# A change to a kernel

A Trainium2 kernel in raw Bass. Each change is traced through the code before it is run; then its result is given, and at the end why.

## The inputs

From the reference program:

~~~python
kernel_name = 'mk_flamingo_gated_d1_seqx_r8_ab13e3'
~~~

The reference program's inputs, by name, type and shape:

~~~text
x: float32 [16, 64, 128]
ctx_1024: float32 [16, 64, 128]
g_xattn: float32 [1]
g_ffn: float32 [1]
L0_xattn_Wk: float32 [128, 128]
L0_xattn_Wv: float32 [128, 128]
L0_xattn_bv: float32 [128]
L0_xattn_Wq: float32 [128, 128]
L0_xattn_bq: float32 [128]
L0_xattn_Wo: float32 [128, 128]
L0_xattn_bo: float32 [128]
L0_ffn_gate_w: float32 [8, 128]
L0_ffn_w1: float32 [512, 8, 128]
L0_ffn_b1: float32 [8, 512]
L0_ffn_w2: float32 [128, 8, 512]
L0_ffn_b2: float32 [8, 128]
~~~

## The kernel

This version passes the check below.

~~~python
from contextlib import ExitStack
import concourse.bass as bass
from concourse import mybir
ALU = mybir.AluOpType
ACT = mybir.ActivationFunctionType
AX_X = mybir.AxisListType.X
F32, F16, BF16 = mybir.dt.float32, mybir.dt.float16, mybir.dt.bfloat16
I32, U32 = mybir.dt.int32, mybir.dt.uint32
P = 128
BATCH, SEQ = 16, 64
TOKENS = BATCH * SEQ
TILES = TOKENS // P
SIZES = [2, 2, 2, 2]
GROUPS = len(SIZES)
STARTS = [sum(SIZES[:g]) for g in range(GROUPS + 1)]
PIECES = [(0, 2), (2, 4), (4, 8)]
PARTS = 4
EXPERTS, TOP_K, FF = 8, 2, 512
BLOCKS = FF // P
SLOTS = TOP_K * TOKENS
SLOT_TILE = P
EDGES = TOKENS // SLOT_TILE
REGION = TOKENS + SLOT_TILE
PAD_ROW = EXPERTS * REGION
N_TILES = (SLOTS - EXPERTS) // SLOT_TILE + EXPERTS
CLOCK_START, CLOCK_ROWS = 6, 8
AHEAD = 4
LOADS = 4
LANES = 32
HID_PS, HIDS, XS = 3, 3, 3
LAG = 2
LAST, ONE_HOTS = 4, 10
SCATTERED = N_TILES - LAST
ROW = P + 2
TARGET, GATE = P, P + 1
NO_TARGET = 4 * SLOTS
EPS = 1e-5
WSCALE = 16.0
SCORE_SCALE = float(P) ** -0.5
(NORM_T, COPY_NORM_T, QUERIES, COPY_QUERIES, SCORES, MAXIMUM, EXPONENT, PROBS_T, COPY_PROBS_T, ATTEND,
 RESIDUAL, X1_T, COPY_X1_T, STATS, RSTD2, CENTRE, ROUTE, CHOOSE, EXP_LOGITS, RANKS, HIGH, LOW, FILL, TWICE,
 SEND_FIRST, SEND_SECOND, VALUES, COPY_VALUES, W1_HIGH, NUMBERS) = range(30)
TIMES = {
    ATTEND: [14.4, 21.9, 28.8, 31.1],
    CENTRE: [17.4, 25.7, 31.5, 35.6],
    CHOOSE: [20.1, 26.6, 32.8, 36.4],
    COPY_NORM_T: [8.2, 10.0, 19.5, 22.4],
    COPY_PROBS_T: [13.9, 20.5, 28.3, 30.6],
    COPY_QUERIES: [9.4, 14.4, 21.9, 23.8],
    COPY_VALUES: [13.3, 20.9],
    COPY_X1_T: [17.0, 25.3, 31.2, 34.5],
    EXPONENT: [11.7, 18.8, 26.4, 29.3],
    EXP_LOGITS: [21.5, 27.9, 34.1, 37.8],
    FILL: [22.0, 28.5, 35.4, 38.8],
    HIGH: [18.1, 27.1, 33.3, 36.8],
    LOW: [18.9, 27.9, 34.1, 37.7],
    MAXIMUM: [11.0, 16.9, 24.6, 25.3],
    NORM_T: [7.5, 9.3, 15.6, 21.0],
    NUMBERS: [11.6],
    PROBS_T: [13.2, 19.9, 27.2, 30.1],
    QUERIES: [8.7, 13.7, 20.4, 23.0],
    RANKS: [21.6, 27.9, 34.1, 37.8],
    RESIDUAL: [15.3, 23.0, 29.7, 32.0],
    ROUTE: [19.3, 25.8, 31.8, 35.0],
    RSTD2: [17.0, 25.7, 32.2, 35.7],
    SCORES: [10.0, 15.1, 22.6, 24.8],
    SEND_FIRST: [23.2, 29.6, 36.7, 41.8],
    SEND_SECOND: [26.7, 33.2, 39.2, 44.3],
    STATS: [16.1, 23.9, 30.5, 34.7],
    TWICE: [19.8, 28.7, 34.9, 38.4],
    VALUES: [10.5, 16.6],
    W1_HIGH: [14.9, 16.0, 22.8, 24.3],
    X1_T: [16.2, 24.0, 30.6, 32.9],
}
ORDER = [(step, g) for _, step, g in sorted((TIMES[step][g], step, g) for step in TIMES for g in range(len(TIMES[step])))]
WQ, WK, WV, WOT, GATEW, BQ, BV, BO, GX, GF, B1 = 0, P, 2 * P, 3 * P, 4 * P, 4 * P + 8, 4 * P + 9, 4 * P + 10, 5 * P + 10, 5 * P + 11, 5 * P + 12
WCOLS = B1 + EXPERTS * BLOCKS
def gated_block(nc, x, ctx_t, wpack, b2, w1, w2, out):
    ctx = ExitStack()
    with ctx:
        def sb(name, shape, dt):
            return ctx.enter_context(nc.sbuf_tensor(name, shape, dt))
        def sem(name):
            return ctx.enter_context(nc.semaphore(name))
        rows_dram = nc.dram_tensor("dispatched", [PAD_ROW + SLOT_TILE, ROW], I32, kind="Internal").ap()
        results_dram = nc.dram_tensor("results", [SLOTS, P], F32, kind="Internal").ap()
        ident = sb("ident", [P, P], F32)
        ident16 = sb("ident16", [P, P], F16)
        before = sb("before", [P, P], BF16)
        ones = sb("ones", [P, P], BF16)
        iota_i = sb("iota_i", [P, EXPERTS], I32)
        region_i = sb("region_i", [P, EXPERTS], I32)
        region = sb("region", [1, EXPERTS], F32)
        region_row = sb("region_row", [P, max(SIZES), EXPERTS], BF16)
        target = sb("target", [P, TILES, TOP_K], I32)
        pad_rows = sb("pad_rows", [P, ROW], I32)
        pad_from = sb("pad_from", [1, EXPERTS], I32)
        minus_half = sb("minus_half", [P, TILES], F32)
        lane_i = sb("lane_i", [P, 1], I32)
        lane_at = sb("lane_at", [P, 1], F32)
        lane = sb("lane", [P, 1], F32)
        token_i = sb("token_i", [P, TOKENS], I32)
        token_no = sb("token_no", [P, TOKENS], F16)
        zeros = sb("zeros", [P, P], F32)
        tile_i = sb("tile_i", [P, N_TILES, EXPERTS], I32)
        tile_no = sb("tile_no", [P, N_TILES, EXPERTS], F32)
        edge_i = sb("edge_i", [P, EXPERTS, EDGES], I32)
        edge = sb("edge", [P, EXPERTS, EDGES], F32)
        upto = sb("upto", [P, EXPERTS, EXPERTS], F32)
        x_sb = sb("x_sb", [P, TILES, P], F32)
        ctx_sb = sb("ctx_sb", [P, TOKENS], F32)
        wp = sb("wp", [P, WCOLS], F32)
        b2_in = sb("b2_in", [2 * LANES, P], F32)
        w1_sb = sb("w1_sb", [P, EXPERTS, FF], F32)
        w2_sb = sb("w2_sb", [P, EXPERTS, FF], F32)
        w1_hi = sb("w1_hi", [P, EXPERTS, FF], F16)
        w1_lo = sb("w1_lo", [P, EXPERTS, FF], F16)
        b2_16 = sb("b2_16", [P, P], F16)
        fused = sb("fused", [P, 3 * P + 1 + EXPERTS], F32)
        mean_out = sb("mean_out", [P, P], F32)
        tanhs = sb("tanhs", [P, 2], F32)
        gelu_first = sb("gelu_first", [P, 2], F32)
        out_bias = sb("out_bias", [P, P], F32)
        stats = sb("stats", [P, TILES, 6], F32)
        meanvar = sb("meanvar", [P, TILES, 2], F32)
        var_eps = sb("var_eps", [P, TILES], F32)
        rstd = sb("rstd", [P, TILES], F32)
        xn = sb("xn", [P, TILES, P], F32)
        xn_t = sb("xn_t", [P, TOKENS], F32)
        q_t = sb("q_t", [P, TOKENS], F32)
        v_sb = sb("v_sb", [P, TILES, P + 1], F32)
        s_max = sb("s_max", [P, TILES], F32)
        s_sub = sb("s_sub", [P, TILES, SEQ], F32)
        probs = sb("probs", [P, TILES, P], F32)
        p_t = sb("p_t", [P, TOKENS], F32)
        rden = sb("rden", [P, TILES], F32)
        neg_x1 = sb("neg_x1", [P, TILES, P], F32)
        stats2 = sb("stats2", [P, TILES, 6], F32)
        meanvar2 = sb("meanvar2", [P, TILES, 2], F32)
        var_eps2 = sb("var_eps2", [P, TILES], F32)
        rstd2 = sb("rstd2", [P, TILES], F32)
        centred = sb("centred", [P, TILES, P], F32)
        x1_t = sb("x1_t", [P, TOKENS], F32)
        sorted_l = sb("sorted_l", [P, TILES, EXPERTS], F32)
        index = sb("index", [P, TILES, EXPERTS], U32)
        choice = sb("choice", [P, TILES, TOP_K, EXPERTS], F32)
        chosen = sb("chosen", [P, TILES, EXPERTS], BF16)
        shifted = sb("shifted", [P, TILES, EXPERTS], F32)
        exps = sb("exps", [P, TILES, EXPERTS], F32)
        exp_sum = sb("exp_sum", [P, TILES], F32)
        exp_rec = sb("exp_rec", [P, TILES], F32)
        place_k = sb("place_k", [P, TILES, TOP_K, EXPERTS], F32)
        slot = sb("slot", [P, TILES, TOP_K], U32)
        rows = sb("rows", [P, TILES, TOP_K, ROW], I32)
        counts = sb("counts", [P, EXPERTS], F32)
        over = sb("over", [P, EXPERTS, EDGES], F32)
        n_tiles = sb("n_tiles", [P, EXPERTS], F32)
        upto_n = sb("upto_n", [P, EXPERTS, EXPERTS], F32)
        ends = sb("ends", [P, EXPERTS], F32)
        past = sb("past", [P, N_TILES, EXPERTS], F32)
        past_n = sb("past_n", [P, N_TILES, EXPERTS], F32)
        tile_e = sb("tile_e", [P, N_TILES], F32)
        tile_base = sb("tile_base", [P, N_TILES], F32)
        tile_row = sb("tile_row", [P, N_TILES], F32)
        tile_row2 = sb("tile_row2", [P, N_TILES], F32)
        tile_rows = sb("tile_rows", [P, N_TILES], I32)
        tile_experts = sb("tile_experts", [P, N_TILES], I32)
        sel = sb("sel", [P, N_TILES], F16)
        in_rows = sb("in_rows", [P, N_TILES, ROW], I32)
        xs_t = sb("xs_t", [P, XS, 2, SLOT_TILE], F16)
        hid = sb("hid", [P, HIDS, BLOCKS, SLOT_TILE], F32)
        y_sb = sb("y_sb", [P, SCATTERED, P], F32)
        y_16 = sb("y_16", [P, LAST, 2, P], F16)
        last_i = sb("last_i", [P, LAST], I32)
        last_token = sb("last_token", [P, LAST], F32)
        whose = sb("whose", [P, LAST, TOKENS], F16)
        row_parts, in_parts = rows[:].bitcast(F16), in_rows[:].bitcast(F16)
        res = sb("res", [P, TILES, TOP_K, P], F32)
        out_sb = sb("out_sb", [P, TILES, P], F32)
        bank = [ctx.enter_context(nc.psum_tensor(f"bank{i}", [P, 512], F32)) for i in range(8)]
        v_bank = [bank[1], bank[5]]
        once = bank[0]
        xnt_bank = bank[4]
        q_bank = bank[7]
        turn = [bank[1], bank[5]]
        probs_bank = [bank[2], bank[6]]
        score = [bank[3], bank[0]]
        LOGIT = max(SIZES) * P
        RANK, COUNT = LOGIT + max(SIZES) * EXPERTS, 0
        xs_ps = [bank[0], bank[4]]
        hid_ps = [bank[1], bank[5], bank[3]]
        y_ps = [bank[2], bank[6]]
        sum_ps = [bank[0], bank[4]]
        chunks = [slice(2 * i, 2 * i + 2) for i in range(4)]
        POOL_CHUNKS, DVE_CHUNKS = (1, 3), (0, 2)
        ld_x, ld_ctx, ld_w = [sem(f"ld_x{i}") for i in range(len(PIECES))], sem("ld_ctx"), sem("ld_w")
        ld_b, ld_w1, ld_w2 = sem("ld_b"), sem("ld_w1"), sem("ld_w2")
        pool_set, ident_ok, probs_zero, consts = sem("pool_set"), sem("ident_ok"), sem("probs_zero"), sem("consts")
        dve_set, ones_ok, pads_set, iotas, eps_added = sem("dve_set"), sem("ones_ok"), sem("pads_set"), sem("iotas"), sem("eps_added")
        zeroed = sem("zeroed")
        fused_ps, fused_ok, tanh_ok = sem("fused_ps"), sem("fused_ok"), sem("tanh_ok")
        bias_ok, mean_set, region_set = sem("bias_ok"), sem("mean_set"), sem("region_set")
        dve = sem("dve")
        var_ok, rstd_ok, xn_ok = sem("var_ok"), sem("rstd_ok"), sem("xn_ok")
        v_ps, v_ok, v_ones = sem("v_ps"), sem("v_ok"), sem("v_ones")
        xnt_ps, xnt_ok, q_ps, q_ok = sem("xnt_ps"), sem("xnt_ok"), sem("q_ps"), sem("q_ok")
        s_ps, sub_ok, prob_ok = sem("s_ps"), sem("sub_ok"), sem("prob_ok")
        pt_ps, pt_ok, o_ps = sem("pt_ps"), sem("pt_ok"), sem("o_ps")
        var2_ok, rstd2_ok, centred_ok = sem("var2_ok"), sem("rstd2_ok"), sem("centred_ok")
        x1_ok, x1t_ps, x1t_ok, logit_ps = sem("x1_ok"), sem("x1t_ps"), sem("x1t_ok"), sem("logit_ps")
        chosen_ok, rank_ps, shift_ok, exps_ok = sem("chosen_ok"), sem("rank_ps"), sem("shift_ok"), sem("exps_ok")
        hi_ok, lo_ok, twice_ok, row_ok = sem("hi_ok"), sem("lo_ok"), sem("twice_ok"), sem("row_ok")
        placed = sem("placed")
        sent, issued = sem("sent"), sem("issued")
        padded, pads_ok, filled = sem("padded"), sem("pads_ok"), sem("filled")
        count_ps, table_ok = sem("count_ps"), sem("table_ok")
        w1hi_ok, w1_ok, b2hi_ok, b2_ok = sem("w1hi_ok"), sem("w1_ok"), sem("b2hi_ok"), sem("b2_ok")
        loaded = [sem(f"loaded{t}") for t in range(N_TILES)]
        xs_in_ps, xs_ok, hid_in_ps, hid_ok = sem("xs_in_ps"), sem("xs_ok"), sem("hid_in_ps"), sem("hid_ok")
        y_in_ps, y_ok = sem("y_in_ps"), sem("y_ok")
        scattered = sem("scattered")
        zeros_set, cleared, tokens_set, y16_ok = sem("zeros_set"), sem("cleared"), sem("tokens_set"), sem("y16_ok")
        last_ps, whose_ok = [sem("last_ps0"), sem("last_ps1")], sem("whose_ok")
        ld_res, out_ok, pool_summed, pool_out_ok, stored = [sem(f"ld_res{i}") for i in range(len(chunks))], sem("out_ok"), sem("pool_summed"), sem("pool_out_ok"), sem("stored")
        x_view = x.rearrange("(t p) d -> p t d", p=P)
        out_view = out.rearrange("(t p) d -> p t d", p=P)
        res_view = results_dram.rearrange("(t p k) d -> p t k d", p=P, k=TOP_K)
        HALF = TILES // 2
        def experts_of(i):
            return slice(i * EXPERTS // PARTS, (i + 1) * EXPERTS // PARTS)
        def group(g):
            return slice(STARTS[g], STARTS[g + 1])
        def tiles_of(g):
            return range(STARTS[g], STARTS[g + 1])
        def tokens(g):
            return slice(STARTS[g] * P, STARTS[g + 1] * P)
        def table_values(engine, table, largest, t):
            return nc.values_load_multi_w_load_instructions(
                table[0:1, t:min(t + LOADS, N_TILES)], engines=[engine.engine], min_val=0, max_val=largest,
                skip_runtime_bounds_check_because="VectorE clamps the table to these bounds")[1]
        def pad_experts(queue, a, b):
            at = nc.values_load_multi_w_load_instructions(
                pad_from[0:1, a:b], engines=[queue.engine], min_val=0, max_val=PAD_ROW - SLOT_TILE,
                skip_runtime_bounds_check_because="an expert's count is at most its region's tokens")[1]
            for e in range(b - a):
                queue.dma_start(rows_dram[bass.ds(at[e], SLOT_TILE), :], pad_rows[:]).then_inc(filled, 16)
        block = ctx.enter_context(nc.Block())
        @block.sync
        def _(sp):
            for i, (a, b) in enumerate(PIECES):
                sp.dma_start(x_sb[:, a:b, :], x_view[:, a:b, :]).then_inc(ld_x[i], 16)
            sp.dma_start(ctx_sb[:], ctx_t).then_inc(ld_ctx, 16)
            sp.wait_ge(zeroed, 1)
            for i in range(2):
                sp.dma_start(b2_in[LANES * i:LANES * i + EXPERTS, :], b2.rearrange("o (e d) -> (o e) d", d=P)).then_inc(ld_b, 16)
            sp.dma_start(w1_sb[:], w1).then_inc(ld_w1, 16)
            sp.dma_start(w2_sb[:], w2).then_inc(ld_w2, 16)
            sp.wait_ge(zeros_set, 1)
            sp.dma_start(results_dram.rearrange("(p j) d -> p j d", p=P), zeros[:, None, :].to_broadcast((P, SLOTS // P, P))).then_inc(cleared, 16)
            sp.wait_ge(pads_set, 1)
            sp.dma_start(rows_dram[PAD_ROW:PAD_ROW + SLOT_TILE, :], pad_rows[:]).then_inc(padded, 16)
            sp.wait_ge(pads_ok, 1)
            pad_experts(sp, 0, EXPERTS // 2)
            sp.wait_ge(table_ok, 1)
            first = [at for t in range(0, AHEAD, LOADS) for at in table_values(sp, tile_rows, PAD_ROW, t)]
            sp.wait_ge(sent, 16 * SLOTS // P)
            sp.wait_ge(filled, 16 * EXPERTS)
            sp.wait_ge(padded, 16)
            for t in range(N_TILES):
                if t >= AHEAD and t % LOADS == 0:
                    first = list(first) + list(table_values(sp, tile_rows, PAD_ROW, t))
                sp.dma_start(in_rows[:, t, :], rows_dram[bass.ds(first[t], SLOT_TILE), :]).then_inc(loaded[t], 16)
            sp.wait_ge(scattered, 16 * SCATTERED)
            for i, q in enumerate(chunks):
                sp.dma_start(res[:, q, :, :], res_view[:, q, :, :]).then_inc(ld_res[i], 16)
            for i, q in enumerate(chunks):
                sp.wait_ge(out_ok, i + 1)
                sp.dma_start(out_view[:, q, :], out_sb[:, q, :]).then_inc(stored, 16)
            sp.wait_ge(stored, 16 * len(chunks))
        def send(pool, g, k):
            pool.wait_ge(row_ok, g + 1)
            if k == 0:
                pool.wait_ge(lo_ok, g + 1)
            else:
                pool.wait_ge(twice_ok, g + 1)
            for t in tiles_of(g):
                pool.indirect_dma_start(rows_dram, bass.IndirectOffsetOnAxis(ap=slot[:, t, k:k + 1], axis=0),
                                        rows[:, t, k, :], None).then_inc(sent, 16)
        @block.gpsimd
        def _(pool):
            pool.memset(ident[:], 0.0).then_inc(pool_set, 1)
            pool.memset(minus_half[:], -0.5).then_inc(pool_set, 1)
            pool.wait_ge(pool_set, 2)
            pool.affine_select(out=ident[:], in_=ident[:], compare_op=ALU.not_equal, fill=1.0, base=0,
                               pattern=[[-1, P]], channel_multiplier=1).then_inc(ident_ok, 1)
            pool.iota(iota_i[:], [[1, EXPERTS]], base=0, channel_multiplier=0).then_inc(iotas, 1)
            pool.iota(region_i[:], [[REGION, EXPERTS]], base=0, channel_multiplier=0).then_inc(iotas, 1)
            pool.iota(target[:], [[TOP_K * P, TILES], [1, TOP_K]], base=0, channel_multiplier=TOP_K).then_inc(iotas, 1)
            pool.iota(tile_i[:], [[1, N_TILES], [0, EXPERTS]], base=0, channel_multiplier=0).then_inc(iotas, 1)
            pool.iota(edge_i[:], [[0, EXPERTS], [SLOT_TILE, EDGES]], base=0, channel_multiplier=0).then_inc(iotas, 1)
            pool.memset(probs[:], 0.0).then_inc(probs_zero, 1)
            pool.iota(lane_i[:], [[0, 1]], base=0, channel_multiplier=1).then_inc(iotas, 1)
            for m in (ident16, b2_16):
                pool.memset(m[:], 0.0).then_inc(pool_set, 1)
            pool.memset(before[:], 1.0).then_inc(pool_set, 1)
            pool.memset(upto[:], 1.0).then_inc(pool_set, 1)
            pool.wait_ge(pool_set, 6)
            pool.affine_select(out=ident16[:], in_=ident16[:], compare_op=ALU.not_equal, fill=1.0, base=0,
                               pattern=[[-1, P]], channel_multiplier=1).then_inc(pool_set, 1)
            pool.affine_select(out=before[:], in_=before[:], compare_op=ALU.is_gt, fill=0.0, base=0,
                               pattern=[[1, P]], channel_multiplier=-1).then_inc(pool_set, 1)
            pool.affine_select(out=upto[:], in_=upto[:], compare_op=ALU.is_ge, fill=0.0, base=0,
                               pattern=[[1, EXPERTS], [-1, EXPERTS]], channel_multiplier=0).then_inc(pool_set, 1)
            sums = 0
            def root(to, with_eps, variance, power):
                nonlocal sums
                sums += 1
                pool.tensor_scalar(with_eps, variance, EPS, None, ALU.add).then_inc(eps_added, 1)
                pool.wait_ge(eps_added, sums)
                return pool.tensor_tensor(to, with_eps, power, ALU.pow)
            for i, (a, b) in enumerate(PIECES):
                h = slice(a, b)
                pool.wait_ge(var_ok, i + 1)
                root(rstd[:, h], var_eps[:, h], meanvar[:, h, 1], minus_half[:, h]).then_inc(rstd_ok, 1)
            pool.wait_ge(pool_set, 9)
            pool.engine_nop().then_inc(consts, 1)
            pool.memset(zeros[:], 0.0).then_inc(zeros_set, 1)
            pool.iota(token_i[:], [[1, TOKENS]], base=0, channel_multiplier=0).then_inc(tokens_set, 1)
            pool.memset(pad_rows[:], 0).then_inc(pool_set, 1)
            pool.wait_ge(pool_set, 10)
            pool.memset(pad_rows[:, TARGET:TARGET + 1], NO_TARGET).then_inc(pads_set, 1)
            def rstd_of(g):
                pool.wait_ge(var2_ok, g + 1)
                root(rstd2[:, group(g)], var_eps2[:, group(g)], meanvar2[:, group(g), 1], minus_half[:, group(g)]).then_inc(rstd2_ok, 1)
            for step, g in ORDER:
                if step == RSTD2:
                    rstd_of(g)
                elif step == SEND_FIRST:
                    send(pool, g, 0)
                elif step == SEND_SECOND:
                    send(pool, g, 1)
            pool.engine_nop().then_inc(issued, 1)
            limit = pool.to_reg(SLOTS - 1)
            pool.wait_ge(cleared, 16)
            for t in range(SCATTERED):
                pool.wait_ge(y_ok, t + 1)
                pool.indirect_dma_start(results_dram, bass.IndirectOffsetOnAxis(ap=in_rows[:].bitcast(U32)[:, t, TARGET:TARGET + 1], axis=0),
                                        y_sb[:, t, :], None, bounds_check=limit,
                                        oob_is_err=False).then_inc(scattered, 16)
            for i, c in enumerate(POOL_CHUNKS):
                q = chunks[c]
                pool.wait_ge(ld_res[c], 16)
                pool.tensor_tensor(out_sb[:, q, :], res[:, q, 0, :], neg_x1[:, q, :], ALU.subtract).then_inc(pool_summed, 1)
                pool.wait_ge(pool_summed, i + 1)
                pool.tensor_tensor(out_sb[:, q, :], out_sb[:, q, :], res[:, q, 1, :], ALU.add).then_inc(pool_out_ok, 1)
        @block.scalar
        def _(act):
            act.dma_start(wp[:], wpack).then_inc(ld_w, 16)
            act.wait_ge(ld_w, 16)
            act.activation(tanhs[:, 0:1], wp[:, GX:GX + 1], ACT.Tanh, scale=-1.0)
            act.activation(tanhs[:, 1:2], wp[:, GF:GF + 1], ACT.Tanh).then_inc(tanh_ok, 1)
            act.wait_ge(fused_ps, 1)
            act.activation(fused[:, 0:P], once[:, 0:P], ACT.Copy)
            act.wait_ge(tanh_ok, 1)
            act.activation(fused[:, P:2 * P], once[:, P:2 * P], ACT.Copy, scale=tanhs[:, 0:1])
            act.activation(fused[:, 2 * P:], once[:, 2 * P:3 * P + 1 + EXPERTS], ACT.Copy).then_inc(fused_ok, 1)
            def copy_values(h):
                act.wait_ge(v_ps, h + 1)
                act.activation(v_sb[:, h * HALF:(h + 1) * HALF, 0:P], v_bank[h][:, :].rearrange("p (t d) -> p t d", d=P),
                               ACT.Copy).then_inc(v_ok, 1)
            def copy_nt(g):
                act.wait_ge(xnt_ps, g + 1)
                act.activation(xn_t[:, tokens(g)], xnt_bank[:, 0:SIZES[g] * P], ACT.Copy).then_inc(xnt_ok, 1)
            def copy_q(g):
                act.wait_ge(q_ps, g + 1)
                act.activation(q_t[:, tokens(g)], q_bank[:, 0:SIZES[g] * P], ACT.Identity,
                               bias=fused[:, 2 * P:2 * P + 1]).then_inc(q_ok, 1)
            def exp_scores(g):
                act.wait_ge(sub_ok, g + 1)
                if g == 0:
                    act.wait_ge(probs_zero, 1)
                for h in range(2):
                    half = slice(h * SEQ, (h + 1) * SEQ)
                    act.activation(probs[half, group(g), half], s_sub[half, group(g), :], ACT.Exp,
                                   scale=SCORE_SCALE).then_inc(prob_ok, 1)
            def copy_pt(g):
                act.wait_ge(pt_ps, g + 1)
                act.activation(p_t[:, tokens(g)], probs_bank[g % 2][:, 0:SIZES[g] * P], ACT.Copy).then_inc(pt_ok, 1)
            def centre(g):
                act.wait_ge(var2_ok, g + 1)
                for t in tiles_of(g):
                    m = act.activation(centred[:, t, :], neg_x1[:, t, :], ACT.Identity, bias=meanvar2[:, t, 0:1], scale=-1.0)
                m.then_inc(centred_ok, 1)
            def copy_x1t(g):
                act.wait_ge(x1t_ps, g + 1)
                act.activation(x1_t[:, tokens(g)], turn[g % 2][:, 0:SIZES[g] * P], ACT.Copy).then_inc(x1t_ok, 1)
            def high_part(g):
                act.wait_ge(rstd2_ok, g + 1)
                act.wait_ge(centred_ok, g + 1)
                for t in tiles_of(g):
                    act.activation(row_parts[:, t, 0, 0:P], centred[:, t, :], ACT.Copy,
                                   scale=rstd2[:, t:t + 1]).then_inc(hi_ok, 1)
            def second_rows(g):
                act.wait_ge(lo_ok, g + 1)
                act.activation(row_parts[:, group(g), 1, 0:2 * P], row_parts[:, group(g), 0, 0:2 * P], ACT.Copy).then_inc(twice_ok, 1)
            def exp_logits(g):
                act.wait_ge(shift_ok, g + 1)
                act.wait_ge(rstd2_ok, g + 1)
                for t in tiles_of(g):
                    m = act.activation(exps[:, t, :], shifted[:, t, :], ACT.Exp, scale=rstd2[:, t:t + 1])
                m.then_inc(exps_ok, 1)
            def weights_hi(to, at, loaded_all, made, i):
                act.wait_ge(loaded_all, 16)
                q = experts_of(i)
                act.activation(to[:, q], at[:, q], ACT.Copy, scale=WSCALE).then_inc(made, 1)
            for step, g in ORDER:
                if step == COPY_VALUES:
                    copy_values(g)
                elif step == COPY_NORM_T:
                    copy_nt(g)
                elif step == COPY_QUERIES:
                    copy_q(g)
                elif step == EXPONENT:
                    exp_scores(g)
                elif step == COPY_PROBS_T:
                    copy_pt(g)
                elif step == CENTRE:
                    centre(g)
                elif step == COPY_X1_T:
                    copy_x1t(g)
                elif step == HIGH:
                    high_part(g)
                elif step == EXP_LOGITS:
                    exp_logits(g)
                elif step == TWICE:
                    second_rows(g)
                elif step == W1_HIGH:
                    weights_hi(w1_hi, w1_sb, ld_w1, w1hi_ok, g)
            act.wait_ge(pads_ok, 1)
            act.wait_ge(pads_set, 1)
            pad_experts(act, EXPERTS // 2, EXPERTS)
            act.wait_ge(ld_b, 32)
            act.wait_ge(pool_set, 6)
            act.activation(b2_16[0:2 * LANES, :], b2_in[:], ACT.Copy, scale=WSCALE).then_inc(b2hi_ok, 1)
            act.activation(gelu_first[:], tanhs[:], ACT.Gelu_apprx_tanh)
            act.wait_ge(table_ok, 1)
            experts = [e for t in range(0, N_TILES, LOADS) for e in table_values(act, tile_experts, EXPERTS - 1, t)]
            b1 = wp[:, B1:B1 + EXPERTS * BLOCKS].rearrange("p (e b) -> p e b", b=BLOCKS)
            for t in range(N_TILES):
                if t >= HIDS:
                    act.wait_ge(y_in_ps, t - HIDS + 1)
                act.wait_ge(hid_in_ps, t + 1)
                for b in range(BLOCKS):
                    mm = act.activation(hid[:, t % HIDS, b, :], hid_ps[t % HID_PS][:, b * P:(b + 1) * P], ACT.Gelu_apprx_tanh,
                                        bias=b1[:, bass.ds(experts[t], 1), b:b + 1], scale=1.0 / WSCALE)
                mm.then_inc(hid_ok, 1)
        @block.tensor
        def _(pe):
            def keep_clock(to, times):
                for _ in range(times):
                    pe.matmul(to, ones[:], ones[:, None, :].to_broadcast((P, 4, P)), start=True, stop=True)
            pe.wait_ge(ones_ok, 1)
            keep_clock(v_bank[0][:, :], CLOCK_START)
            pe.wait_ge(ld_w, 16)
            pe.wait_ge(dve_set, 1)
            ps = once
            pe.matmul(ps[:, 0:P], wp[:, WQ:WQ + P], wp[:, WK:WK + P], start=True, stop=True)
            pe.matmul(ps[:, P:2 * P], wp[:, WV:WV + P], wp[:, WOT:WOT + P], start=True, stop=True)
            pe.matmul(ps[:, 2 * P:2 * P + 1], wp[:, WK:WK + P], wp[:, BQ:BQ + 1], start=True, stop=True)
            pe.matmul(ps[:, 2 * P + 1:3 * P + 1], out_bias[:], wp[:, WOT:WOT + P], start=True, stop=True)
            pe.wait_ge(mean_set, 1)
            pe.matmul(ps[:, 3 * P + 1:3 * P + 1 + EXPERTS], mean_out[:], wp[:, GATEW:GATEW + EXPERTS], start=True, stop=True).then_inc(fused_ps, 1)
            def values(h):
                if h == 0:
                    pe.wait_ge(ld_ctx, 16)
                    pe.wait_ge(fused_ok, 1)
                for j in range(HALF):
                    t = h * HALF + j
                    pe.matmul(v_bank[h][:, j * P:(j + 1) * P], ctx_sb[:, t * P:(t + 1) * P], fused[:, P:2 * P],
                              start=j == 0, stop=False)
                if h == 0:
                    pe.wait_ge(bias_ok, 1)
                pe.matmul(v_bank[h][:, :], ident[:], out_bias[:, None, :].to_broadcast((P, HALF, P)), start=False, stop=True).then_inc(v_ps, 1)
            def norm_t(g):
                pe.wait_ge(xn_ok, STARTS[g + 1])
                if g:
                    pe.wait_ge(xnt_ok, g)
                for j in range(SIZES[g]):
                    mm = pe.transpose(xnt_bank[:, j * P:(j + 1) * P], xn[:, STARTS[g] + j, :], ident[:])
                mm.then_inc(xnt_ps, 1)
            def queries(g):
                pe.wait_ge(xnt_ok, g + 1)
                if g == 0:
                    pe.wait_ge(fused_ok, 1)
                if g:
                    pe.wait_ge(q_ok, g)
                pe.matmul(q_bank[:, 0:SIZES[g] * P], fused[:, 0:P], xn_t[:, tokens(g)],
                          start=True, stop=True).then_inc(q_ps, 1)
            def scores(g):
                pe.wait_ge(q_ok, g + 1)
                if g == 0:
                    pe.wait_ge(ld_ctx, 16)
                if g >= 2:
                    pe.wait_ge(x1_ok, STARTS[g - 1])
                for j in range(SIZES[g]):
                    for h in range(2):
                        at = (STARTS[g] + j) * P + h * SEQ
                        mm = pe.matmul(score[g % 2][h * SEQ:(h + 1) * SEQ, j * SEQ:(j + 1) * SEQ],
                                       q_t[:, at:at + SEQ], ctx_sb[:, at:at + SEQ],
                                       start=True, stop=True)
                mm.then_inc(s_ps, 1)
            def probs_t(g):
                pe.wait_ge(prob_ok, 2 * (g + 1))
                if g >= 2:
                    pe.wait_ge(pt_ok, g - 1)
                for j in range(SIZES[g]):
                    mm = pe.transpose(probs_bank[g % 2][:, j * P:(j + 1) * P], probs[:, STARTS[g] + j, :], ident[:])
                mm.then_inc(pt_ps, 1)
            def attend(g):
                pe.wait_ge(pt_ok, g + 1)
                if g == 0:
                    pe.wait_ge(v_ones, 1)
                if g < 2:
                    pe.wait_ge(v_ok, g + 1)
                for j in range(SIZES[g]):
                    mm = pe.matmul(score[g % 2][:, j * (P + 1):(j + 1) * (P + 1)], p_t[:, (STARTS[g] + j) * P:(STARTS[g] + j + 1) * P],
                                   v_sb[:, STARTS[g] + j, :], start=True, stop=True)
                mm.then_inc(o_ps, 1)
            def x1_turn(g):
                pe.wait_ge(x1_ok, STARTS[g + 1])
                if g >= 2:
                    pe.wait_ge(placed, g - 1)
                for j in range(SIZES[g]):
                    mm = pe.transpose(turn[g % 2][:, j * P:(j + 1) * P], neg_x1[:, STARTS[g] + j, :], ident[:])
                mm.then_inc(x1t_ps, 1)
            def route(g):
                pe.wait_ge(x1t_ok, g + 1)
                for j in range(SIZES[g]):
                    at = LOGIT + j * EXPERTS
                    mm = pe.matmul(turn[g % 2][:, at:at + EXPERTS], x1_t[:, (STARTS[g] + j) * P:(STARTS[g] + j + 1) * P],
                                   fused[:, 3 * P + 1:], start=True, stop=True)
                mm.then_inc(logit_ps, 1)
            def ranks(g):
                pe.wait_ge(chosen_ok, g + 1)
                if g == 0:
                    pe.wait_ge(consts, 1)
                    pe.wait_ge(region_set, 1)
                n = SIZES[g]
                def into(j):
                    return turn[g % 2][:, RANK + j * EXPERTS:RANK + n * EXPERTS]
                def counted(u, j):
                    return chosen[:, u, None, :].to_broadcast((P, n - j, EXPERTS))
                pe.matmul(into(0), before[:], chosen[:, group(g), :], start=True, stop=False)
                mm = pe.matmul(into(0), ones[:], region_row[:, 0:n, :], start=False, stop=n == 1 and g == 0)
                for u in range(STARTS[g]):
                    mm = pe.matmul(into(0), ones[:], counted(u, 0), start=False, stop=n == 1 and u == STARTS[g] - 1)
                for j in range(1, n):
                    mm = pe.matmul(into(j), ones[:], counted(STARTS[g] + j - 1, j), start=False, stop=j == n - 1)
                mm.then_inc(rank_ps, 1)
            pe.wait_ge(ident_ok, 1)
            for step, g in ORDER:
                if step == VALUES:
                    values(g)
                elif step == NORM_T:
                    norm_t(g)
                elif step == QUERIES:
                    queries(g)
                elif step == SCORES:
                    scores(g)
                elif step == PROBS_T:
                    probs_t(g)
                elif step == ATTEND:
                    attend(g)
                elif step == X1_T:
                    x1_turn(g)
                elif step == ROUTE:
                    route(g)
                elif step == RANKS:
                    ranks(g)
            for t in range(TILES):
                mm = pe.matmul(xnt_bank[:, COUNT:COUNT + EXPERTS], ones[:], chosen[:, t, :],
                               start=t == 0, stop=t == TILES - 1)
            mm.then_inc(count_ps, 1)
            def turn_rows(t):
                pe.wait_ge(loaded[t], 16)
                to = xs_ps[t % 2][:, :].bitcast(F16)
                for c in range(2):
                    mm = pe.transpose(to[:, c * P:(c + 1) * P], in_parts[:, t, c * P:(c + 1) * P], ident16[:])
                mm.then_inc(xs_in_ps, 1)
            def hidden(t, e):
                pe.wait_ge(xs_ok, t + 1)
                hi, lo = xs_t[:, t % XS, 0, :], xs_t[:, t % XS, 1, :]
                if HID_PS <= t < LAG + HID_PS - 1:
                    pe.wait_ge(hid_ok, t - HID_PS + 1)
                for b in range(BLOCKS):
                    to = hid_ps[t % HID_PS][:, b * P:(b + 1) * P]
                    f = slice(b * P, (b + 1) * P)
                    pe.matmul(to, w1_hi[:, bass.ds(e, 1), f], hi, start=True, stop=False)
                    pe.matmul(to, w1_hi[:, bass.ds(e, 1), f], lo, start=False, stop=False)
                    mm = pe.matmul(to, w1_lo[:, bass.ds(e, 1), f], hi, start=False, stop=True)
                mm.then_inc(hid_in_ps, 1)
            def output(t, e):
                if t >= 2:
                    pe.wait_ge(y_ok, min(t - 1, SCATTERED))
                if t - 2 >= SCATTERED:
                    pe.wait_ge(y16_ok, t - 1 - SCATTERED)
                to = y_ps[t % 2][:, 0:P]
                pe.matmul(to, sel[:, t:t + 1].to_broadcast((P, P)), b2_16[:], start=True, stop=False)
                pe.wait_ge(hid_ok, t + 1)
                for b in range(BLOCKS):
                    mm = pe.matmul(to, hid[:, t % HIDS, b, :], w2_sb[:, bass.ds(e, 1), b * P:(b + 1) * P], start=False, stop=b == BLOCKS - 1)
                mm.then_inc(y_in_ps, 1)
            def sum_last(t):
                i = t - SCATTERED
                pe.wait_ge(y16_ok, i + 1)
                if i == 0:
                    pe.wait_ge(whose_ok, LAST)
                for h in range(2):
                    for j in range(HALF):
                        to = sum_ps[h][:, j * P:(j + 1) * P]
                        at = whose[:, i, (h * HALF + j) * P:(h * HALF + j + 1) * P]
                        pe.matmul(to, at, y_16[:, i, 0, :], start=i == 0 and j == 0, stop=False)
                        mm = pe.matmul(to, at, y_16[:, i, 1, :], start=False, stop=i == LAST - 1 and j == HALF - 1)
                    if i == LAST - 1:
                        mm.then_inc(last_ps[h], 1)
            pe.wait_ge(row_ok, GROUPS)
            pe.wait_ge(table_ok, 1)
            keep_clock(y_ps[0][:, :], CLOCK_ROWS)
            experts = [e for t in range(0, N_TILES, LOADS) for e in table_values(pe, tile_experts, EXPERTS - 1, t)]
            for t in range(LAG):
                turn_rows(t)
            pe.wait_ge(w1_ok, PARTS)
            for t in range(N_TILES + LAG + 1):
                if t < N_TILES:
                    hidden(t, experts[t])
                if t + LAG < N_TILES:
                    turn_rows(t + LAG)
                if t == LAG:
                    pe.wait_ge(ld_w2, 16)
                    pe.wait_ge(b2_ok, 1)
                if LAG <= t < N_TILES + LAG:
                    output(t - LAG, experts[t - LAG])
                if t - LAG - 1 >= SCATTERED:
                    sum_last(t - LAG - 1)
        @block.vector
        def _(v):
            done = 0
            def then(instruction):
                nonlocal done
                instruction.then_inc(dve, 1)
                done += 1
                return done
            v.memset(b2_in[:], 0.0).then_inc(zeroed, 1)
            v.memset(ones[:], 1.0).then_inc(ones_ok, 1)
            then(v.memset(region_row[:], 0.0))
            v.memset(v_sb[:, :, P:P + 1], 1.0).then_inc(v_ones, 1)
            v.wait_ge(ident_ok, 1)
            v.tensor_scalar(mean_out[:], ident[:], -1.0, 1.0 / P, ALU.mult, ALU.add).then_inc(mean_set, 1)
            v.wait_ge(ld_w, 16)
            v.tensor_copy(out_bias[:], wp[:, BV:BV + 1].to_broadcast((P, P))).then_inc(dve_set, 1)
            def normalise(i):
                v.wait_ge(rstd_ok, i + 1)
                for t in range(*PIECES[i]):
                    v.tensor_scalar(xn[:, t, :], x_sb[:, t, :], meanvar[:, t, 0:1], rstd[:, t:t + 1],
                                    ALU.subtract, ALU.mult).then_inc(xn_ok, 1)
            for i, (a, b) in enumerate(PIECES):
                tiles = range(a, b)
                v.wait_ge(ld_x[i], 16)
                for t in tiles:
                    n = then(v.bn_stats(stats[:, t, :], x_sb[:, t, :]))
                v.wait_ge(dve, n)
                for t in tiles:
                    m = v.bn_aggr(meanvar[:, t, :], stats[:, t, :])
                m.then_inc(var_ok, 1)
                if i:
                    normalise(i - 1)
            v.wait_ge(fused_ok, 1)
            n = then(v.tensor_tensor(out_bias[:], fused[:, 2 * P + 1:3 * P + 1], wp[:, BO:BO + P], ALU.add))
            v.wait_ge(dve, n)
            v.wait_ge(tanh_ok, 1)
            v.tensor_scalar(out_bias[:], out_bias[:], tanhs[:, 0:1], None, ALU.mult).then_inc(bias_ok, 1)
            normalise(len(PIECES) - 1)
            def bias_low():
                v.wait_ge(b2hi_ok, 1)
                low = slice(LANES, 2 * LANES)
                v.scalar_tensor_tensor(b2_16[low, :], b2_in[low, :], WSCALE, b2_16[low, :], ALU.mult, ALU.subtract).then_inc(b2_ok, 1)
            def numbers():
                v.wait_ge(iotas, 6)
                n = then(v.tensor_scalar(lane_at[:], lane_i[:], LANES - 0.5, -float(LANES), ALU.is_gt, ALU.mult))
                then(v.tensor_copy(region[:], region_i[0:1, :]))
                v.wait_ge(dve, 1)
                v.tensor_copy(region_row[0:1, :, :], region_i[0:1, None, :].to_broadcast((1, max(SIZES), EXPERTS))).then_inc(region_set, 1)
                then(v.tensor_copy(tile_no[:], tile_i[:]))
                then(v.tensor_copy(edge[:], edge_i[:]))
                then(v.tensor_copy(rows[:, :, :, TARGET], target[:]))
                v.wait_ge(dve, n)
                n = then(v.tensor_tensor(lane[:, 0:1], lane_at[:], lane_i[:], ALU.add))
                v.wait_ge(dve, n)
            def score_max(g):
                s = score[g % 2][:, 0:SIZES[g] * SEQ].rearrange("p (j s) -> p j s", j=SIZES[g])
                v.wait_ge(s_ps, g + 1)
                n = then(v.tensor_reduce(s_max[:, group(g)], s, AX_X, ALU.max))
                v.wait_ge(dve, n)
                v.tensor_tensor(s_sub[:, group(g), :], s, s_max[:, group(g), None].to_broadcast((P, SIZES[g], SEQ)),
                                ALU.subtract).then_inc(sub_ok, 1)
            def residual(g):
                attended = score[g % 2][:, 0:SIZES[g] * (P + 1)].rearrange("p (j c) -> p j c", j=SIZES[g])
                v.wait_ge(o_ps, g + 1)
                n = then(v.reciprocal(rden[:, group(g)], attended[:, :, P]))
                v.wait_ge(dve, n)
                for j in range(SIZES[g]):
                    t = STARTS[g] + j
                    v.scalar_tensor_tensor(neg_x1[:, t, :], attended[:, j, 0:P], rden[:, t:t + 1],
                                           x_sb[:, t, :], ALU.mult, ALU.subtract).then_inc(x1_ok, 1)
            def statistics(g):
                v.wait_ge(x1_ok, STARTS[g + 1])
                for t in tiles_of(g):
                    n = then(v.bn_stats(stats2[:, t, :], neg_x1[:, t, :]))
                v.wait_ge(dve, n)
                for t in tiles_of(g):
                    m = v.bn_aggr(meanvar2[:, t, :], stats2[:, t, :])
                m.then_inc(var2_ok, 1)
            def choose(g):
                def logits(t):
                    at = LOGIT + (t - STARTS[g]) * EXPERTS
                    return turn[g % 2][:, at:at + EXPERTS]
                v.wait_ge(logit_ps, g + 1)
                for t in tiles_of(g):
                    n = then(v.max(sorted_l[:, t, :], logits(t)))
                v.wait_ge(dve, n)
                for t in tiles_of(g):
                    n = then(v.max_index(index[:, t, :], sorted_l[:, t, :], logits(t)))
                v.wait_ge(dve, n)
                n = then(v.tensor_tensor(choice[:, group(g), :, :], iota_i[:, None, None, :].to_broadcast((P, SIZES[g], TOP_K, EXPERTS)),
                                         index[:, group(g), 0:TOP_K, None].to_broadcast((P, SIZES[g], TOP_K, EXPERTS)), ALU.is_equal))
                v.tensor_tensor(shifted[:, group(g), :], sorted_l[:, group(g), :],
                                sorted_l[:, group(g), 0:1].to_broadcast((P, SIZES[g], EXPERTS)), ALU.subtract).then_inc(shift_ok, 1)
                v.wait_ge(dve, n)
                v.tensor_tensor(chosen[:, group(g), :], choice[:, group(g), 0, :], choice[:, group(g), 1, :],
                                ALU.add).then_inc(chosen_ok, 1)
            def low_parts(g):
                for t in tiles_of(g):
                    v.wait_ge(hi_ok, t + 1)
                    m = v.scalar_tensor_tensor(row_parts[:, t, 0, P:2 * P], centred[:, t, :], rstd2[:, t:t + 1],
                                               row_parts[:, t, 0, 0:P], ALU.mult, ALU.subtract)
                m.then_inc(lo_ok, 1)
            def fill_rows_of(g):
                v.wait_ge(exps_ok, g + 1)
                n = then(v.tensor_reduce(exp_sum[:, group(g)], exps[:, group(g), :], AX_X, ALU.add))
                v.wait_ge(dve, n)
                n = then(v.reciprocal(exp_rec[:, group(g)], exp_sum[:, group(g)]))
                v.wait_ge(dve, n)
                then(v.scalar_tensor_tensor(rows[:].bitcast(F32)[:, group(g), :, GATE], exps[:, group(g), 0:TOP_K], tanhs[:, 1:2],
                                            exp_rec[:, group(g), None].to_broadcast((P, SIZES[g], TOP_K)), ALU.mult, ALU.mult))
                v.wait_ge(rank_ps, g + 1)
                ranked = turn[g % 2][:, RANK:RANK + SIZES[g] * EXPERTS].rearrange("p (j e) -> p j e", j=SIZES[g])
                v.tensor_tensor(place_k[:, group(g), :, :], choice[:, group(g), :, :],
                                ranked[:, :, None, :].to_broadcast((P, SIZES[g], TOP_K, EXPERTS)), ALU.mult).then_inc(placed, 1)
                v.wait_ge(placed, g + 1)
                with nc.allow_low_precision(reason="a sum of one row number below 2 ** 24 and zeros, taken in FP32 and stored as an integer"):
                    v.tensor_reduce(slot[:, group(g), :], place_k[:, group(g), :, :], AX_X, ALU.add).then_inc(row_ok, 1)
            def weights_lo(to, at, hi, hi_made, made_lo, i):
                q = experts_of(i)
                v.wait_ge(hi_made, i + 1)
                v.scalar_tensor_tensor(to[:, q, :], at[:, q, :], WSCALE, hi[:, q, :], ALU.mult, ALU.subtract).then_inc(made_lo, 1)
            for step, g in ORDER:
                if step == NUMBERS:
                    numbers()
                elif step == MAXIMUM:
                    score_max(g)
                elif step == RESIDUAL:
                    residual(g)
                elif step == STATS:
                    statistics(g)
                elif step == CHOOSE:
                    choose(g)
                elif step == LOW:
                    low_parts(g)
                elif step == FILL:
                    fill_rows_of(g)
            v.wait_ge(count_ps, 1)
            n = then(v.tensor_copy(counts[:], xnt_bank[:, COUNT:COUNT + EXPERTS]))
            v.wait_ge(dve, n)
            v.tensor_tensor(pad_from[:], counts[0:1, :], region[:], ALU.add).then_inc(pads_ok, 1)
            n = then(v.tensor_tensor(over[:], counts[:, :, None].to_broadcast((P, EXPERTS, EDGES)), edge[:], ALU.is_gt))
            v.wait_ge(dve, n)
            n = then(v.tensor_reduce(n_tiles[:], over[:], AX_X, ALU.add))
            v.wait_ge(dve, n)
            n = then(v.tensor_tensor(upto_n[:], upto[:], n_tiles[:, None, :].to_broadcast((P, EXPERTS, EXPERTS)), ALU.mult))
            v.wait_ge(dve, n)
            n = then(v.tensor_reduce(ends[:], upto_n[:], AX_X, ALU.add))
            v.wait_ge(dve, n)
            n = then(v.tensor_tensor(past[:], tile_no[:], ends[:, None, :].to_broadcast((P, N_TILES, EXPERTS)), ALU.is_ge))
            v.wait_ge(dve, n)
            then(v.tensor_reduce(tile_e[:], past[:], AX_X, ALU.add))
            n = then(v.tensor_tensor(past_n[:], past[:], n_tiles[:, None, :].to_broadcast((P, N_TILES, EXPERTS)), ALU.mult))
            v.wait_ge(dve, n)
            n = then(v.tensor_reduce(tile_base[:], past_n[:], AX_X, ALU.add))
            v.wait_ge(dve, n)
            then(v.tensor_scalar(sel[:], tile_e[:], lane[:, 0:1], 1.0 / WSCALE, ALU.is_equal, ALU.mult))
            then(v.tensor_scalar(tile_experts[:], tile_e[:], float(EXPERTS - 1), None, ALU.min))
            n = then(v.tensor_tensor(tile_row[:], tile_no[:, :, 0], tile_base[:], ALU.subtract))
            v.wait_ge(dve, n)
            n = then(v.tensor_scalar(tile_row2[:], tile_e[:], float(REGION // SLOT_TILE), None, ALU.mult))
            v.wait_ge(dve, n)
            n = then(v.tensor_tensor(tile_base[:], tile_row[:], tile_row2[:], ALU.add))
            v.wait_ge(dve, n)
            v.tensor_scalar(tile_rows[:], tile_base[:], float(SLOT_TILE), float(PAD_ROW), ALU.mult, ALU.min).then_inc(table_ok, 1)
            v.wait_ge(issued, 1)
            for i in range(PARTS):
                weights_lo(w1_lo, w1_sb, w1_hi, w1hi_ok, w1_ok, i)
            def copy_rows(t):
                v.wait_ge(xs_in_ps, t + 1)
                if t >= XS:
                    v.wait_ge(hid_in_ps, t - XS + 1)
                v.tensor_copy(xs_t[:, t % XS, :, :], xs_ps[t % 2][:, :].bitcast(F16)[:, 0:2 * SLOT_TILE].rearrange("p (c s) -> p c s", c=2)).then_inc(xs_ok, 1)
            def gated(t):
                v.wait_ge(y_in_ps, t + 1)
                gate = in_rows[:].bitcast(F32)[:, t, GATE:GATE + 1]
                if t < SCATTERED:
                    v.tensor_scalar(y_sb[:, t, :], y_ps[t % 2][:, 0:P], gate, None, ALU.mult).then_inc(y_ok, 1)
                else:
                    i = t - SCATTERED
                    n = then(v.tensor_scalar(y_16[:, i, 0, :], y_ps[t % 2][:, 0:P], gate, None, ALU.mult))
                    v.wait_ge(dve, n)
                    v.scalar_tensor_tensor(y_16[:, i, 1, :], y_ps[t % 2][:, 0:P], gate, y_16[:, i, 0, :], ALU.mult, ALU.subtract).then_inc(y16_ok, 1)
            def last_tokens():
                v.wait_ge(tokens_set, 1)
                then(v.tensor_copy(token_no[:], token_i[:]))
                for t in range(SCATTERED, N_TILES):
                    v.wait_ge(loaded[t], 16)
                n = then(v.tensor_scalar(last_i[:], in_rows[:, SCATTERED:N_TILES, TARGET], 1, None, ALU.logical_shift_right))
                v.wait_ge(dve, n)
                n = then(v.tensor_copy(last_token[:], last_i[:]))
                v.wait_ge(dve, n)
            def one_hot(i):
                v.tensor_scalar(whose[:, i, :], token_no[:], last_token[:, i:i + 1], None, ALU.is_equal).then_inc(whose_ok, 1)
            def base_sum(c):
                q = chunks[c]
                v.wait_ge(ld_res[c], 16)
                n = then(v.tensor_tensor(out_sb[:, q, :], res[:, q, 0, :], neg_x1[:, q, :], ALU.subtract))
                v.wait_ge(dve, n)
                return then(v.tensor_tensor(out_sb[:, q, :], out_sb[:, q, :], res[:, q, 1, :], ALU.add))
            for t in range(N_TILES + LAG):
                if t == 0:
                    for u in range(LAG):
                        copy_rows(u)
                    bias_low()
                if t + LAG < N_TILES:
                    copy_rows(t + LAG)
                if t >= LAG:
                    gated(t - LAG)
                if t == ONE_HOTS:
                    last_tokens()
                if ONE_HOTS < t <= ONE_HOTS + LAST:
                    one_hot(t - ONE_HOTS - 1)
                if t == N_TILES + LAG - 2:
                    summed = [base_sum(DVE_CHUNKS[0])]
            summed.append(base_sum(DVE_CHUNKS[1]))
            for i, q in enumerate(chunks):
                v.wait_ge(last_ps[i // 2], 1)
                if i in POOL_CHUNKS:
                    v.wait_ge(pool_out_ok, POOL_CHUNKS.index(i) + 1)
                else:
                    v.wait_ge(dve, summed[DVE_CHUNKS.index(i)])
                v.tensor_tensor(out_sb[:, q, :], out_sb[:, q, :], sum_ps[i // 2][:, (i % 2) * 2 * P:(i % 2 + 1) * 2 * P].rearrange(
                    "p (t d) -> p t d", d=P), ALU.add).then_inc(out_ok, 1)
def kernel(**inputs):
    import numpy as np
    import concourse.bacc as bacc
    from concourse.bass_utils import run_bass_kernel_spmd
    a = {name: np.asarray(value) for name, value in inputs.items()}
    wide = [a["L0_xattn_Wq"], a["L0_xattn_Wk"], a["L0_xattn_Wv"], a["L0_xattn_Wo"].T, a["L0_ffn_gate_w"].T,
            a["L0_xattn_bq"][:, None], a["L0_xattn_bv"][:, None],
            np.broadcast_to(a["L0_xattn_bo"][None, :], (P, P)),
            np.broadcast_to(a["g_xattn"][None, :], (P, 1)), np.broadcast_to(a["g_ffn"][None, :], (P, 1)),
            a["L0_ffn_b1"].reshape(EXPERTS * BLOCKS, P).T]
    arrays = {
        "x": a["x"].reshape(TOKENS, P),
        "ctx_t": a["ctx_1024"].reshape(TOKENS, P).T,
        "wpack": np.concatenate(wide, axis=1),
        "b2": a["L0_ffn_b2"].reshape(1, EXPERTS * P),
        "w1": a["L0_ffn_w1"].transpose(2, 1, 0),
        "w2": a["L0_ffn_w2"].reshape(P, EXPERTS, BLOCKS, P).transpose(3, 1, 2, 0).reshape(P, EXPERTS, FF),
    }
    arrays = {f"in_{name}": np.ascontiguousarray(value) for name, value in arrays.items()}
    nc = bacc.Bacc("TRN2", target_bir_lowering=False, num_devices=1)
    args = [nc.dram_tensor(name, value.shape, mybir.dt.from_np(value.dtype), kind="ExternalInput").ap()
            for name, value in arrays.items()]
    out = nc.dram_tensor("out", (TOKENS, P), F32, kind="ExternalOutput").ap()
    gated_block(nc, *args, out)
    result = run_bass_kernel_spmd(nc, [arrays], core_ids=[0])
    return result.results[0]["out"].reshape(BATCH, SEQ, P)
~~~

## The check

Each version is built for the chip and then run in the instruction-level simulator with its race detector on. The run must end, and the outputs must be finite and agree with the reference within bounds. A version can fail by a data race, a semaphore race, a deadlock, NaN or inf, wrong values, a read of memory that it has not written, or a refusal by the build. The simulator fills memory that was never written with NaN and refuses most reads of bytes that still belong to an earlier tile.

## Change 1, to the kernel above

~~~diff
--- before.py
+++ after.py
@@ -29,7 +29,7 @@
 LANES = 32
 HID_PS, HIDS, XS = 3, 3, 3
 LAG = 2
-LAST, ONE_HOTS = 4, 10
+LAST, ONE_HOTS = 8, 5
 SCATTERED = N_TILES - LAST
 ROW = P + 2
 TARGET, GATE = P, P + 1
~~~

### Trace

1. The diff has one hunk: `LAST, ONE_HOTS = 4, 10` becomes `8, 5`. `N_TILES` = 2040//128 + 8 = 23, so `SCATTERED` falls from 19 to 15. This touches the shapes of `y_sb`, `y_16`, `last_i`, `last_token` and `whose`, and the waits on `scattered`, `y_ok`, `y16_ok` and `whose_ok`. It also moves the trip at which `sum_last` starts on `sum_ps` (bank0, bank4) and the trips of `last_tokens` and `one_hot`.

2. Space. `y_sb` loses 4·512 = 2048 B and `y_16` gains 4·512 = 2048 B. `whose` gains 4·2048 = 8192 B, and the two small tables gain 32 B. The weights take about 48 KiB, the twelve 4 KiB buffers another 48 KiB, and the rest roughly 65 to 70 KiB. Growth of 8 KiB stays far under the 208 KiB that the Trainium skill's SBUF page calls usable.

3. Early one-hots. On VectorE, `t == 5` runs `last_tokens`, which waits on `loaded[15]` to `loaded[22]`. Could a load depend on VectorE being past trip 5? The sync loop issues all 23 loads after `table_ok`, `sent`, `filled` and `padded`; none comes from the tile loop. Trips 6 to 13 run `one_hot(0..7)`, so `whose_ok` reaches 8 = `LAST`. No stall appears.

4. Counts. `gated` gives `y_ok` 15 increments and `y16_ok` 8. Pool scatters 15 tiles, and sync waits `16 * SCATTERED` = 240. `output(16)` waits `y_ok` >= min(15, 15); `output(17)` waits `y_ok` >= 15 and `y16_ok` >= 1; `output(22)` waits `y16_ok` >= 6. Each follows the `gated` call that frees the matching y bank. Rows not scattered stay zero through `cleared`, and `sum_last` adds them. These agree.

5. `sum_last` trips. PE calls `sum_last(t - LAG - 1)` when `t - 3 >= 15`, so it begins at trip 18 and ends at trip 25 with i = 7. Earlier it began at trip 22. Its targets are `sum_ps = [bank[0], bank[4]]`, while `xs_ps = [bank[0], bank[4]]` too. Does `turn_rows` still use those banks? `if t + LAG < N_TILES: turn_rows(t + LAG)` runs through trip 20, which makes tile 22. The former start at 22 came after that; the new start at 18 does not.

6. Trip 18 on PE: `hidden(18)`, `turn_rows(20)` into bank0, `output(16)`, then `sum_last(15)`. This last waits `y16_ok` >= 1 and `whose_ok` >= 8, then writes bank0 at columns 0 to 511, the first matmul with `start=True`, and then bank4.

7. Is the VectorE read of bank0 by `copy_rows(20)` finished by then? VectorE trip 17 runs `copy_rows(19)` and `gated(15)`, the latter giving `y16_ok` = 1. Trip 18 runs `copy_rows(20)` only afterwards. The PE wait for `xs_ok` >= 21 sits in `hidden(20)`, at trip 20. `output(16)` asks only `y_ok` 15 and `hid_ok` 17, and `hidden(18)` asks `xs_ok` 19. Thus no wait orders the matmul write to bank0 after the tensor_copy read of the same bytes. The reverse order is absent as well: `copy_rows(20)` waits `xs_in_ps` >= 21, incremented before the sums. The PSUM page warns that two engines on one bank and quadrant at once collide.

8. Bank4 at the same trip: `copy_rows(19)` precedes `gated(15)` in VectorE's FIFO, and `gated(15)` signals `y16_ok`, so that read is covered for `sum_last(15)`. At trip 19, however, `turn_rows(21)` writes bank4 and `sum_last(16)` writes it again after `y16_ok` >= 2. That comes from `gated(16)` at VectorE trip 18, before `copy_rows(21)` at trip 19. The same hole repeats, and again at trip 20 in bank0.

9. Values. `turn_rows(21)` at trip 19 overwrites words 0 to 127 of bank4, which already hold partial sums; `turn_rows(22)` does so in bank0 at trip 20. By the same page a 2-byte transpose never accumulates and also clears the bank's written bits, so later non-start matmuls overwrite earlier partial sums. Wrong sums are therefore certain wherever tile 15 holds real rows.

10. Deadlock is not seen: `turn_rows(20)` precedes the `sum_last(15)` wait, and `gated(15)` needs only `output(15)` at PE trip 17. `base_sum` at VectorE trip 23 waits on loads that follow 15 scatters, all earlier.

11. Two faults stand: the unordered bank0 access between PE sums and the VectorE copy of tile 20, and the clobbered partial sums. The first is met at trip 18 and the detector sees it before the outputs are compared, so a data race is the forecast.

Verdict before the run: it fails with a data race (chance of passing: 2 in 100).

### Result

The version failed with a data race.

~~~text
PsumBankConflict: PSUM bank conflict (core 0): DVE READ(bank0) and the earlier PE WRITE(bank0) both use PSUM bank 0, partitions 0-31, and nothing orders them: the earlier instruction is PE instruction #484 and engine DVE is only synchronized with PE instructions through #471.
Prior Instruction I-2943 :  PE Matmult out=[dt.float32@bank0_set+384:[[512, 128], [1, 128]]] in=[dt.float16@y_16_set+128:[[2048, 128], [1, 128]], dt.float16@whose_set+384:[[8192, 128], [1, 128]]] start_tensor_calc=False stop_tensor_calc=False tile_size=(128, 128) tile_position=(0, 0) 
Current Instruction I-3774 : DVE TensorCopy wait:S[hid_in_ps]>=18 out=[dt.float16@xs_t_set+512:[[768, 128], [1, 256]]] in=[dt.float16@bank0_set:[[1024, 128], [1, 256]]]  update:S[xs_ok]++1
~~~

## Trying a fix

Step 7 found this fault: `copy_rows(20)` is the DVE TensorCopy with `hid_in_ps` >= 18, and `sum_last(15)` wrote `bank0_set+384` as PE #484, past #471. Steps 8 and 9 extend it. A repair must start `sum_last` after every `turn_rows` and `copy_rows`.

~~~diff
--- before.py
+++ after.py
@@ -641,6 +641,7 @@
                 if LAG <= t < N_TILES + LAG:
                     output(t - LAG, experts[t - LAG])
-                if t - LAG - 1 >= SCATTERED:
-                    sum_last(t - LAG - 1)
+                if t >= N_TILES - 1:
+                    for u in range(SCATTERED if t == N_TILES - 1 else t - LAG - 1, t - LAG):
+                        sum_last(u)
         @block.vector
         def _(v):
~~~

At trip 22 `hidden(22)` waits `xs_ok` >= 23, so all transposes are issued and all copies finished before bank0 and bank4 take sums. That trip sums tiles 15 to 19; trips 23 to 25 sum 20, 21 and 22, which keeps eight sums and the start and stop flags. Its highest wait, `y16_ok` >= 5, needs only `output(19)` from trip 21, so no deadlock appears. The remaining risk is a hidden fault or the values of eight fp16 split tiles. Chance of passing: 93 in 100.

The patched version passed the check.

The pass confirms that the new trips satisfy the check; it was not run on a chip. The patch cures the fault and keeps `8, 5`. It moves four sums later: tiles 15 to 18 are summed at trip 22, not at trips 18 to 21. "A repair must start `sum_last` after every" is too strong, since sums in banks that no other stage uses at that time would also do. Only bank7 is free of `xs_ps`, `hid_ps` and `y_ps`, and the sums fill two banks, so that repair would need another layout. The deadlock argument weighed only trip 22. At trip 25 `sum_last(22)` waits `y16_ok` >= 8, which `gated(22)` gives after `output(22)` of PE trip 24, so that wait is met too.

## Why change 1 failed

The deciding rule, in the message and the Trainium skill's PSUM page, is that accesses by two engines to one bank and quadrant need an order between them. Before the change, the sums began at trip 22, after the wait of `hidden(22)` for `xs_ok` >= 23. A chip's results would be harmed (not run): the page has collisions corrupt reads, and later transposes overwrite sums and clear written bits.

The trace in hindsight. The forecast of a data race was right, by the right cause. Steps 5 to 7 decided it, and the message names the pair of step 7.

Step 2 is false at "the rest roughly 65 to 70 KiB": recounted from the declarations, the rest is about 79 KiB before the change. With 48 + 48 and 8 KiB of growth the total is near 183 KiB, still under 208.

The result settles that the build accepts the space. Step 9's clobbered sums follow from the code but are not shown by the run; the patched version lacks that fault, since `turn_rows(22)` at trip 20 precedes its first sum at trip 22.

To carry over. When a constant moves the start of an accumulation into PSUM banks shared with an earlier stage, compute the first trip of the sums against the last write and last read of that stage, and find the wait that covers that last read.
